# A change to a kernel

A Trainium2 kernel in raw Bass. Each change is traced through the code before it is run; then its result is given, and at the end why.

## The inputs

The reference program's inputs, by name, type and shape:

~~~text
x: float32 [4, 96, 56, 56]
L0_conv_w_qkv: float32 [144, 96]
L0_conv_w_proj: float32 [96, 48]
L0_conv_b_proj: float32 [96]
L1_conv_w_in: float32 [384, 96]
L1_conv_conv_w: float32 [192, 1, 3, 3]
L1_conv_conv_b: float32 [192]
L1_conv_x_proj_weight: float32 [8, 38, 192]
L1_conv_dt_projs_weight: float32 [8, 192, 6]
L1_conv_dt_projs_bias: float32 [8, 192]
L1_conv_A_logs: float32 [1536, 16]
L1_conv_Ds: float32 [1536]
L1_conv_ln_w: float32 [192]
L1_conv_ln_b: float32 [192]
L1_conv_w_out: float32 [96, 192]
L2_conv_w1: float32 [192, 96]
L2_conv_b1: float32 [192]
L2_conv_w2: float32 [96, 192]
L2_conv_b2: float32 [96]
L2_conv_ln_w: float32 [96]
L2_conv_ln_b: float32 [96]
L3_conv_in_proj_w: float32 [384, 96]
L3_conv_conv_w: float32 [192, 1, 3, 3]
L3_conv_conv_b: float32 [192]
L3_conv_x_proj_w: float32 [4, 38, 192]
L3_conv_dt_proj_w: float32 [4, 192, 6]
L3_conv_dt_proj_b: float32 [4, 192]
L3_conv_A_log: float32 [4, 192, 16]
L3_conv_Ds: float32 [4, 192]
L3_conv_ln_g: float32 [192]
L3_conv_ln_b: float32 [192]
L3_conv_c1_w: float32 [384, 192, 1, 1]
L3_conv_c1_b: float32 [384]
L3_conv_bn1_g: float32 [384]
L3_conv_bn1_b: float32 [384]
L3_conv_bn1_m: float32 [384]
L3_conv_bn1_v: float32 [384]
L3_conv_c2_w: float32 [384, 1, 3, 3]
L3_conv_c2_b: float32 [384]
L3_conv_bn2_g: float32 [384]
L3_conv_bn2_b: float32 [384]
L3_conv_bn2_m: float32 [384]
L3_conv_bn2_v: float32 [384]
L3_conv_c3_w: float32 [96, 384, 1, 1]
L3_conv_c3_b: float32 [96]
L3_conv_se1_w: float32 [48, 96]
L3_conv_se1_b: float32 [48]
L3_conv_se2_w: float32 [96, 48]
L3_conv_se2_b: float32 [96]
~~~

## The kernel

This version passes the check below. Parts that the changes do not touch are left out, as marked.

~~~python
from contextlib import ExitStack
import numpy as np
import concourse.bass as bass
from concourse import mybir
F32 = mybir.dt.float32
BF16 = mybir.dt.bfloat16
ALU = mybir.AluOpType
ACT = mybir.ActivationFunctionType
AX = mybir.AxisListType
H = W = 56
L = H * W
T = 448
NT = L // T
C = 96
NI = 4
class Chip:
    def __init__(self, nc, ctx, D):
        self.nc, self.D, self.names = nc, D, 0
        self.PS = ctx.enter_context(nc.psum_tensor("PS", [128, 8, 512], F32))
    def sb(self, ctx, name, shape, dt=F32):
        self.names += 1
        return ctx.enter_context(self.nc.sbuf_tensor(f"{name}_{self.names}", shape, dt))
    def sem(self, ctx, name):
        self.names += 1
        return ctx.enter_context(self.nc.semaphore(f"{name}_{self.names}"))
# ... lines 26 to 32 left out
class Sems:
    def __init__(self, chip, ctx):
        self.chip, self.ctx, self.held = chip, ctx, []
    def __call__(self, name):
        s = self.chip.sem(self.ctx, name)
        self.held.append(s)
        return s
    def zero(self):
        nums = sorted(s.num for s in self.held)
        runs = []
        for n in nums:
            if runs and runs[-1][1] == n:
                runs[-1][1] = n + 1
            else:
                runs.append([n, n + 1])
        for a, b in runs:
            self.chip.nc.all_engine_barrier(sems_to_clear=range(a, b))
def view(t, off, dims, parts=None):
    base = t[:] if not isinstance(t, bass.AP) else t
    p = list(base.ap[0])
    if parts is not None:
        p[1] = parts
# ... lines 55 to 88 stand in the diff
                            ("mean96", [C, C], F32), ("sel", [C, 16, 128], BF16), ("identb", [128, 128], BF16), ("nidentb", [128, 128], BF16),
                            ("nident", [128, 128], F32),
                            ("ones", [128, 128], F32), ("eps5", [128, 1], F32), ("one", [128, 1], F32),
                            ("mone", [128, 1], F32), ("lneps", [128, 1], F32)):
        K[name] = chip.sb(ctx, name, shape, dt)
    with ExitStack() as c2:
        sems = Sems(chip, c2)
        ld = sems("const_ld")
        wide = chip.sb(c2, "selw", [C, 16, 128])
        def sp(e):
            for name in ("ident", "gn", "blk", "mean96"):
                e.dma_start(K[name][:], D[name]).then_inc(ld, 16)
            e.dma_start(wide[:], D["sel"]).then_inc(ld, 16)
            e.wait_ge(ld, 80)
        def dve(e):
            e.memset(K["ones"][:], 1.0)
            e.memset(K["eps5"][:], 1e-5)
            e.memset(K["one"][:], 1.0)
            e.memset(K["mone"][:], -1.0)
            e.memset(K["lneps"][:], 13.815510557964274)
            e.wait_ge(ld, 80)
            e.tensor_copy(K["identb"][:], K["ident"][:])
            e.tensor_scalar(K["nident"][:], K["ident"][:], -1.0, None, ALU.mult)
            e.tensor_scalar(K["nidentb"][:], K["ident"][:], -1.0, None, ALU.mult)
            e.tensor_copy(K["sel"][:], wide[:])
# ... lines 114 to 119 left out
NG, NS = 3 * NI, 13 * NT
# ... lines 121 to 124 left out
def max_units(at):
    return range(at * 175 // NS, (at + 1) * 175 // NS)
def prep_items(at):
    return [f for f in range(PREP) if 3 * f // 2 + 1 == at]
def finish_item(at):
    if 35 <= at < 35 + 2 * NT:
        return ("scale" if (at - 35) % 2 == 0 else "add"), (at - 35) // 2
    return {9: ("out", 0), 22: ("recip", 0)}.get(at, (None, 0))
def bank7_uses():
# ... lines 134 to 147 left out
    last = None
    for g in range(NG):
        b, h = divmod(g, 3)
        for at in range(NS):
            if last is not None:
                use("comb", *last)
                last = None
            m = g * NS + at - 3
            if m >= 0 and m % 13 == 12:
                last = divmod(m // 13, NT)
            what, qc = finish_item(at)
            if g and what == "add":
                use("add", g - 1, qc)
            if h == 1 and b + 1 < NI:
                for f in prep_items(at):
# ... lines 163 to 170 left out
def attention(chip, K, D, src, dst, scr):
    PS = chip.PS
    scale = float(C) ** -0.5
    B7 = bank7_uses()
    with ExitStack() as ctx:
        sb = lambda n, s, d=F32: chip.sb(ctx, n, s, d)
# ... lines 177 to 179 left out
        xres, xg = sb("xres", [C, 2, L]), sb("xg", [C, L])
# ... lines 181 to 193 left out
        small = sb("small", [128, 8])
        s_, m_, v_, r_ = (small[0:C, i:i + 1] for i in range(4))
        pm = PS[0:C, 7, 0:1]
        sems = Sems(chip, ctx)
        w_ld, xg_ld = sems("w_ld"), sems("xg_ld")
        x_ld = [sems("x_ld") for _ in range(2)]
        ones, v_one = sems("ones"), sems("v_one")
        b7_full, b7_free = sems("b7_full"), sems("b7_free")
        gn_dve, gn_act = sems("gn_dve"), sems("gn_act")
# ... lines 203 to 211 left out
        def pe(e):
            def norm(b, f):
                k = B7["norm", b, f]
                if f == 1:
                    e.wait_ge(gn_dve, 4 * b + 1)
                    e.wait_ge(b7_free, k)
                    e.matmul(pm, K["gn"][:], s_, start=True, stop=True).then_inc(b7_full, 1)
                else:
                    e.wait_ge(gn_act, b + 1)
                    e.wait_ge(b7_free, k)
                    e.matmul(pm, K["gn"][:], v_, start=True, stop=True).then_inc(b7_full, 1)
            def qk(b, t):
                e.wait_ge(gn_dve, 4 * b + 4)
                e.wait_ge(b7_free, B7["qk", b, t])
                e.matmul(PS[0:C, 7, 0:T], wqk[:], xg[:, t * T:t * T + T], start=True, stop=True).then_inc(b7_full, 1)
            def values(b, t):
                k0, kn = KT[t]
                e.wait_ge(b7_free, B7["v", b, t])
                e.matmul(PS[0:kn, 7, 0:48], xg[:, k0:k0 + kn], wv[:], start=True, stop=True).then_inc(b7_full, 1)
# ... lines 231 to 247 left out
            def rows(g, i):
# ... lines 249 to 251 left out
                tiles = range(4 * i, min(4 * i + 4, 25))
# ... lines 253 to 257 left out
            def pv(m):
                g, at = divmod(m, NS)
# ... lines 260 to 286 left out
            last = None
            for g in range(NG):
# ... lines 289 to 293 left out
                for at in range(NS):
# ... lines 295 to 306 left out
                    if last is not None:
                        combine(*last)
                        last = None
# ... lines 310 to 313 left out
                    elif m >= 0 and m % 13 == 12:
                        pv(m)
                        last = divmod(m // 13, NT)
# ... lines 317 to 332 left out
        def act(e):
# ... lines 334 to 383 left out
            last = None
            for g in range(NG):
                b, h = divmod(g, 3)
                for at in range(NS):
# ... lines 388 to 393 left out
                    e.activation(Pr[0:kn, n % NPR, 0:nt, :], PS[0:kn, 2 * (n % 2):2 * (n % 2) + nt, 0:T], ACT.Exp,
                                 scale=scale).then_inc(s_exp, 1)
                    if last is not None:
                        combine(*last)
                        last = None
                    if n >= 3 and (n - 3) % 13 == 12:
                        out(n - 3)
                        last = divmod((n - 3) // 13, NT)
# ... lines 402 to 409 left out
        def dve(e):
            def prep(b, f):
                x = xg[:]
                if f == 0:
                    e.wait_ge(xg_ld, 16 * (b + 1))
                    e.reduce_sum(s_, x, axis=AX.X).then_inc(gn_dve, 1)
                elif f == 1:
                    e.wait_ge(b7_full, B7["norm", b, 1] + 1)
                    e.tensor_copy(m_, pm).then_inc(b7_free, 1)
                elif f == 2:
                    e.wait_ge(b7_free, B7["norm", b, 1] + 1)
                    e.tensor_scalar(x, x, m_, None, ALU.subtract).then_inc(gn_dve, 1)
                elif f == 5:
                    e.wait_ge(b7_free, B7["norm", b, 4] + 1)
                    e.reciprocal(s_, r_).then_inc(gn_dve, 1)
                elif f == 6:
                    e.wait_ge(gn_dve, 4 * b + 3)
                    e.tensor_scalar(x, x, s_, None, ALU.mult).then_inc(gn_dve, 1)
                elif 8 <= f < 8 + 2 * NT:
                    t = (f - 8) // 2
                    cols = slice(t * T, t * T + T)
                    if f % 2 == 0:
                        e.wait_ge(qk_hi, NT * b + t + 1)
                        e.tensor_tensor(rem[:, t % 2, :], PS[0:C, 7, 0:T], parts[0][:, cols],
                                        ALU.subtract).then_inc(b7_free, 1)
                    else:
                        e.wait_ge(qk_mid, NT * b + t + 1)
                        e.tensor_tensor(parts[2][:, cols], rem[:, t % 2, :], parts[1][:, cols],
                                        ALU.subtract).then_inc(qk_low, 1)
            def maximum(g, u):
# ... lines 440 to 442 left out
                e.tensor_reduce(mx[0:qn, t, i:i + 1], PS[0:qn, 5 + n % 2, 0:T], AX.X, ALU.max).then_inc(mx_red, 1)
            def negative(g):
                steps = 5 * g
                e.wait_ge(mx_red, 175 * (g + 1))
                e.tensor_reduce(mr[:], mx[:], AX.X, ALU.max).then_inc(summed, 1)
                e.wait_ge(summed, steps + 1)
                e.tensor_scalar(mr[:], mr[:], -1.0, None, ALU.mult).then_inc(summed, 1)
# ... lines 450 to 454 left out
                e.tensor_tensor(mr2[:], mr[:], nm[:, :, 0], ALU.subtract).then_inc(summed, 1)
# ... lines 456 to 458 left out
                e.tensor_tensor(nm[:, :, 2], mr2[:], nm[:, :, 1], ALU.subtract).then_inc(neg, 1)
            def finish(g, what, qc):
                b, h = divmod(g, 3)
                cols = slice(qc * T, qc * T + T)
                if what == "recip":
                    e.wait_ge(den_in, 16 * (g + 1))
                    e.reciprocal(dn[:], dn[:]).then_inc(recip, 1)
                elif what == "scale":
                    e.wait_ge(recip_in, 16 * (g + 1))
                    if g or qc >= 2:
                        back = divmod(g * NT + qc - 2, NT)
                        e.wait_ge(b7_full, B7["add", back[0], back[1]] + 1)
                    e.tensor_tensor(oh[:, qc % 2, :], ost[0:16, g % 2, cols], rb[:, cols], ALU.mult).then_inc(scaled, 1)
                elif what == "add":
                    x = xres[:, b % 2, cols]
                    e.wait_ge(b7_full, B7["add", g, qc] + 1)
                    if h == 0:
                        e.wait_ge(x_ld[b % 2], 16 * (b // 2 + 1))
                        e.scalar_tensor_tensor(out=x, in0=PS[0:C, 7, 0:T], scalar=bp[:], in1=x, op0=ALU.add,
                                               op1=ALU.add).then_inc(b7_free, 1)
                    else:
                        e.wait_ge(b7_free, B7["add", g - 1, qc] + 1)
                        e.tensor_tensor(x, PS[0:C, 7, 0:T], x, ALU.add).then_inc(b7_free, 1)
# ... lines 482 to 492 left out
            for g in range(NG):
                b, h = divmod(g, 3)
                for at in range(NS):
# ... lines 496 to 499 left out
                    if g:
                        finish(g - 1, what, qc)
                    for u in units:
                        maximum(g + 1, u)
                    if h == 1 and b + 1 < NI:
                        for f in prep_items(at):
# ... lines 506 to 508 left out
            finish(NG - 1, "recip", 0)
            for qc in range(NT):
                finish(NG - 1, "scale", qc)
                finish(NG - 1, "add", qc)
        def pool(e):
            e.memset(V[:], 1.0).then_inc(v_one, 1)
        def sp(e):
            def load_g(b):
                if b:
                    e.wait_ge(b7_full, B7["v", b - 1, 24] + 1)
                e.dma_start(xg[:], src[b]).then_inc(xg_ld, 16)
            def load(b):
                if b >= 2:
                    e.wait_ge(x_out[b % 2], 16 * NT * (b // 2))
                e.dma_start(xres[:, b % 2, :], src[b]).then_inc(x_ld[b % 2], 16)
            def stack(g):
# ... lines 525 to 530 left out
                for j, (a, c) in enumerate([(0, 0), (0, 1), (1, 0), (1, 1), (0, 2), (2, 0)]):
# ... lines 532 to 534 left out
            def finish(g, what, qc):
                b, h = divmod(g, 3)
                d0, d1 = scr[2 * (g % 2)], scr[2 * (g % 2) + 1]
                if what == "out":
                    e.wait_ge(b7_free, B7["comb", g, NT - 1] + 1)
                    e.dma_start(d0, ost[16:17, g % 2, :]).then_inc(den_out, 16)
                    e.wait_ge(den_out, 16 * (g + 1))
                    if g:
                        e.wait_ge(recip_out, 16 * g)
                    e.dma_start(dn[:], d0.rearrange("a (p f) -> (a p) f", p=112)).then_inc(den_in, 16)
                elif what == "recip":
                    e.wait_ge(recip, g + 1)
                    e.dma_start(d1.rearrange("a (p f) -> (a p) f", p=112), dn[:]).then_inc(recip_out, 16)
                    e.wait_ge(recip_out, 16 * (g + 1))
                    if g:
                        e.wait_ge(scaled, NT * g)
                    e.dma_start(rb[:], d1.broadcast_to([16, L])).then_inc(recip_in, 16)
                elif what == "add" and h == 2:
                    cols = slice(qc * T, qc * T + T)
                    e.wait_ge(b7_free, B7["add", g, qc] + 1)
                    e.dma_start(dst[b][:, cols], xres[:, b % 2, cols]).then_inc(x_out[b % 2], 16)
            for t, k in ((wqk, "wqk"), (wv, "wv"), (wp, "wp"), (bp, "bp"), (comb, "comb")):
                e.dma_start(t[:], D[k]).then_inc(w_ld, 16)
# ... lines 558 to 561 left out
            for g in range(NG):
# ... lines 563 to 569 left out
                for at in range(NS):
                    what, qc = finish_item(at)
                    if g:
                        finish(g - 1, what, qc)
# ... lines 574 to 576 left out
            finish(NG - 1, "out", 0)
            finish(NG - 1, "recip", 0)
            for qc in range(NT):
                finish(NG - 1, "add", qc)
            for b in range(2):
                e.wait_ge(x_out[b], 16 * NT * 2)
                e.wait_ge(x_ld[b], 32)
        chip.stage(pe, act, dve, pool, sp)
        sems.zero()
def pieces(order, j, w):
    j8 = 8 * j
    if order == 0:
        return [(j8 * w, [[w, 8], [1, 56]], 0, [[56, 8], [1, 56]])]
    if order == 1:
        return [(j8, [[1, 8], [w, 56]], 0, [[56, 8], [1, 56]])]
    step, n1 = (w + 1, 56 - j8) if order == 2 else (w - 1, j8 + 1)
    wrap = -56 if order == 2 else 56
    out = [(j8, [[1, 8], [step, n1]], 0, [[56, 8], [1, n1]])]
    if n1 < 56:
        out.append((j8 + wrap + n1 * step, [[1, 8], [step, 56 - n1]], n1, [[56, 8], [1, 56 - n1]]))
    return out
def run_dims(off, dims, rev):
    return (T - 1 - off, [[-s, n] for s, n in dims]) if rev else (off, dims)
def mirrored(off, dims, ro, rd):
    back = lambda o, ds: o + sum((k - 1) * s for s, k in ds)
    return back(off, dims), [[-s, k] for s, k in dims], T - 1 - back(ro, rd), rd
class Layer:
    def __init__(self, pre, ratio, scans, width, dup):
# ... lines 605 to 619 stand in the diff
        dy, dx = k // 3, k % 3
        x = pad[:, c, 8 * t + dy:8 * t + dy + 8, dx:dx + 56]
        if k == 0:
            e.tensor_scalar(o, x, cw[:, c, 0:1], None, ALU.mult).then_inc(done, 1)
        else:
# ... lines 625 to 688 stand in the diff
                    if t:
# ... lines 690 to 737 stand in the diff
                    e.dma_start(zd[pair, :, c - 3, t * T:t * T + T], zst[:, c - 3, :]).then_inc(z_out[c - 3], 16)
            for c in range(3):
# ... lines 740 to 745 stand in the diff
    NK, ratio = len(lay.scans), lay.ratio
    ON_DVE = 1 if ratio else 2
    NBS = 5 if ratio else 6
    HB, YB, XB = (3, 4, 7) if ratio else (2, 4, 7)
    NA, NW = (4, 3) if ratio else (2, 0)
    NQS = NK * NT
    NG = 16 * NQS
    NU = 3 * NG
    n = H * w
    X = PS[:, XB, 0:T]
    def use(q, what, c=0):
        return 7 * q + {"proj": 0, "delta": 1, "total": 4}[what] + c
    def tile(q):
        k, j = divmod(q, NT)
        order, rev = lay.scans[k]
        return k, j, order, rev, (NT - 1 - j if rev else j)
    with ExitStack() as ctx:
        sb = lambda n, s, d=F32: chip.sb(ctx, n, s, d)
# ... lines 764 to 784 left out
        sems = Sems(chip, ctx)
# ... lines 786 to 802 left out
        def pe(e):
# ... lines 804 to 813 left out
            def pre_delta(q, c):
                e.wait_ge(x_free, use(q, "delta", c))
                e.matmul(X, dw[:, q // NT % 2, c, :], dts[:], start=True, stop=True).then_inc(x_full, 1)
            def total(q, c):
# ... lines 818 to 822 left out
                e.matmul(X, K["ident"][:], du[:, s, c, :], start=True, stop=False)
                e.matmul(X, K["nident" if ratio else "ident"][:], w1[:, c, :], start=False, stop=False)
                e.wait_ge(logd, 3 * q + c + 1)
                e.matmul(X, K["ident"][:], logs(q)[:, c, :], start=False, stop=False)
                e.matmul(X, K["ident"][:], dl[:, s, c, :], start=False, stop=True).then_inc(x_full, 1)
# ... lines 828 to 839 left out
            def gather_n(g):
                q, nn = divmod(g, 16)
                for c in range(3):
# ... lines 843 to 848 left out
                    e.matmul(PS[:, YB + c, 0:T], K["ident"][:], Hc[:, g % NHC, c, :], start=False,
                             stop=(nn == 15)).then_inc(y_done, 1)
            def seed(q, c):
                k, j, order, rev, jj = tile(q)
# ... lines 853 to 872 left out
        def act(e):
            def gather(q, c):
                k, j, order, rev, jj = tile(q)
# ... lines 876 to 882 left out
            def keep_rows(q):
                if q:
                    e.wait_ge(rows_out, 32 * q)
                e.activation(rows[:], PS[0:64, XB, 0:T], ACT.Copy).then_inc(x_free, 1)
# ... lines 887 to 897 left out
            def positive(q, c):
                s, k = q % 2, q // NT
                e.activation(dl[:, s, c, :], X, ACT.Relu, bias=db[:, k, c:c + 1]).then_inc(x_free, 1)
            def expo(q, c):
                d = du[:, q % 2, c, :]
                e.wait_ge(x_free, use(q, "delta", c) + 1)
                e.activation(d, d, ACT.Exp, scale=-1.0).then_inc(expd, 1)
            def one_plus(q, c):
# ... lines 906 to 908 left out
                e.activation(w1[:, c, :], du[:, q % 2, c, :], ACT.Identity, bias=K["one"][:]).then_inc(onep, 1)
            def minus_w(q, c):
                e.wait_ge(onep, 3 * q + c + 1)
                e.activation(w1[:, c, :], w1[:, c, :], ACT.Identity, scale=-1.0, bias=K["one"][:]).then_inc(minus, 1)
            def loga(q, c):
# ... lines 914 to 916 left out
                e.activation(logs(q)[:, c, :], du[:, q % 2, c, :], ACT.Ln, bias=K["one"][:]).then_inc(logd, 1)
            def delta(q, c):
                e.wait_ge(x_full, use(q, "total", c) + 1)
                e.activation(dl[:, q % 2, c, :], X, ACT.Copy).then_inc(x_free, 1)
# ... lines 921 to 941 left out
            def merge(q, c):
                k, j, order, rev, jj = tile(q)
# ... lines 944 to 948 left out
            def decay(u):
# ... lines 950 to 954 left out
                e.activation(decay_at(u), dl[:, q % 2, c, :], ACT.Exp, scale=A[:, q // NT, c, nn:nn + 1]).then_inc(a_done, 1)
            def weight(u):
# ... lines 957 to 961 left out
                e.activation(PS[:, u % NW, 0:T], cs[:, q % 2, c, :], ACT.Tanh, scale=A2[:, q // NT, c, nn:nn + 1],
                             bias=K["lneps"][:]).then_inc(w_done, 1)
            def keep_psum(g):
                nn = g % 16
                e.wait_ge(h_done, ON_DVE * (g + 1))
                e.activation(st[:, nn, 0:ON_DVE], PS[:, HB:HB + ON_DVE, T - 1], ACT.Copy).then_inc(st_done, 1)
# ... lines 968 to 981 left out
            made = 0
# ... lines 983 to 1182 left out
class NormGate:
    def __init__(self, chip, sb, sems, K, yacc, w, zd, pair, lg, lb):
        self.PS, self.K, self.yacc, self.w = chip.PS, K, yacc, w
        self.src, self.lg, self.lb = zd[pair], lg, lb
        self.ysum, self.sqsum = sb("ysum", [128, 2, T]), sb("sqsum", [128, 2, T])
        self.sq, self.z = sb("sq", [128, 2, 3, T]), sb("z", [128, 2, 3, T])
        self.sd, self.rs = sb("sd", [112, 2, 8]), sb("rs", [112, 2, 8])
        self.wide = sb("wide", [112, 2, 4, 128])
        self.z_ld = [sems("z_ld") for _ in range(2)]
        self.summed, self.mean_mm, self.centred = sems("summed"), sems("mean_mm"), sems("centred")
        self.squared, self.sq_summed, self.var_mm = sems("squared"), sems("sq_summed"), sems("var_mm")
        self.rooted, self.inverse, self.widened = sems("rooted"), sems("inverse"), sems("widened")
        self.spread_mm, self.scaled, self.shifted, self.gated = (sems(n) for n in ("spread_mm", "scaled", "shifted", "gated"))
# ... lines 1196 to 1237 left out
    def act_root(self, e, t):
# ... lines 1239 to 1241 left out
        e.activation(self.sd[:, t % 2, :], self.PS[0:112, 6, 0:8], ACT.Sqrt,
                     bias=self.K["eps5"][0:112, :]).then_inc(self.rooted, 1)
# ... lines 1244 to 1288 left out
def tail1(chip, K, D, pair, src, dst, yacc, zd):
    PS, w = chip.PS, L1.width
    with ExitStack() as ctx:
        sb = lambda n, s, d=F32: chip.sb(ctx, n, s, d)
        wo, lg, lb = sb("wo", [128, 2, 3, C]), sb("lg", [128, 3]), sb("lb", [128, 3])
        xr, yo = sb("xr", [C, 4, T]), sb("yo", [C, 4, T])
        sems = Sems(chip, ctx)
# ... lines 1296 to 1298 left out
        x_ld, y_out = ([sems(s) for _ in range(4)] for s in ("x_ld", "y_out"))
        def pe(e):
            def out(t, i):
                u = 2 * t + i
                if u == 0:
                    e.wait_ge(w_ld, 32)
                e.wait_ge(norm.gated, t + 1)
                if u >= 4:
                    e.wait_ge(added, u - 3)
                for c in range(3):
                    a = e.matmul(PS[0:C, u % 4, 0:T], wo[:, i, c, :], norm.y(c, t), start=(c == 0), stop=(c == 2))
                a.then_inc(out_mm, 1)
            for r in range(NT + 3):
                if r < NT:
                    norm.pe_mean(e, r)
                if 0 <= r - 1 < NT:
                    norm.pe_var(e, r - 1)
                if r >= 3:
                    out(r - 3, 0)
                if 0 <= r - 1 < NT:
                    norm.pe_spread(e, r - 1)
                if r >= 3:
                    out(r - 3, 1)
        def act(e):
            e.wait_ge(l_ld, 32)
            for r in range(NT + 2):
                if r >= 2:
                    norm.act_shift(e, r - 2)
                if r < NT:
                    norm.act_square(e, r)
                if 0 <= r - 1 < NT:
                    norm.act_root(e, r - 1)
                    norm.act_widen(e, r - 1)
        def dve(e):
            def add(t, i):
                u = 2 * t + i
                s = u % 4
                e.wait_ge(out_mm, u + 1)
                e.wait_ge(x_ld[s], 16 * (u // 4 + 1))
                if u >= 4:
                    e.wait_ge(y_out[s], 16 * (u // 4))
                e.tensor_tensor(yo[:, s, :], PS[0:C, s, 0:T], xr[:, s, :], ALU.add).then_inc(added, 1)
            norm.dve_sum(e, 0)
            e.memset(wo[:], 0.0).then_inc(wo_zero, 1)
            e.wait_ge(l_ld, 32)
            for r in range(NT + 3):
                if r + 1 < NT:
                    norm.dve_sum(e, r + 1)
                if r < NT:
                    norm.dve_centre(e, r)
                if 0 <= r - 1 < NT:
                    norm.dve_inverse(e, r - 1)
                if r >= 4:
                    add(r - 4, 1)
                if 0 <= r - 1 < NT:
                    norm.dve_scale(e, r - 1)
                if r >= 3:
                    add(r - 3, 0)
            add(NT - 1, 1)
        def pool(e):
            for r in range(NT + 2):
                if r < NT:
                    norm.pool_sum(e, r)
                if r >= 2:
                    norm.pool_gate(e, r - 2)
# ... lines 1364 to 1392 left out
class Fold:
    def __init__(self, sb, sems, name, K, bias):
        self.K, self.bias = K, bias
        self.t, self.o = sb(name, [128, 4, 3]), sb(name + "o", [128, 2, 3])
        self.root, self.step = sems("root"), sems("step")
    def act(self, e):
        e.activation(self.o[:, 0], self.t[:, 3], ACT.Sqrt, bias=self.K["eps5"][:]).then_inc(self.root, 1)
    def dve(self, e):
        t, o = self.t, self.o
        e.wait_ge(self.root, 1)
        e.reciprocal(o[:, 1], o[:, 0]).then_inc(self.step, 1)
        e.wait_ge(self.step, 1)
        e.tensor_tensor(o[:, 0], o[:, 1], t[:, 0], ALU.mult).then_inc(self.step, 1)
        e.wait_ge(self.step, 2)
        e.tensor_tensor(o[:, 1], self.bias, t[:, 2], ALU.subtract).then_inc(self.step, 1)
        e.wait_ge(self.step, 3)
        e.tensor_tensor(o[:, 1], o[:, 1], o[:, 0], ALU.mult).then_inc(self.step, 1)
        e.wait_ge(self.step, 4)
        e.tensor_tensor(o[:, 1], o[:, 1], t[:, 1], ALU.add).then_inc(self.step, 1)
# ... lines 1412 to 1416 left out
def tail3(chip, K, D, pair, src, dst, yacc, zd):
    PS, w = chip.PS, L3.width
    NK = 2 * NT
    with ExitStack() as ctx:
        sb = lambda n, s, d=F32: chip.sb(ctx, n, s, d)
        lg, lb = sb("lg", [128, 3]), sb("lb", [128, 3])
        b1, b2 = sb("b1", [128, 3]), sb("b2", [128, 3])
        w1, cw, w3 = sb("w1", [128, 2, 3, 384]), sb("cw", [128, 3, 9]), sb("w3", [128, 3, C])
        diag = sb("diag", [128, 9, 128])
        c3b, s1w, s1b = sb("c3b", [C, 1]), sb("s1w", [C, 48]), sb("s1b", [48, 1])
        s2w, s2b = sb("s2w", [48, C]), sb("s2b", [C, 1])
        pad = sb("pad", [128, 3, 58, 58])
        cv = sb("cv", [128, 2, 3, T])
        acc = sb("acc", [128, 2, 3, T])
        t3, xr = sb("t3", [C, 2, L]), sb("xr", [C, L])
        sums, sm, s1, s2 = sb("sums", [C, 2, NT]), sb("sm", [C, 1]), sb("s1", [48, 1]), sb("s2", [C, 1])
        sems = Sems(chip, ctx)
# ... lines 1434 to 1436 left out
        l_ld, w1_zero, w1_ld, w_ld, x_ld = sems("l_ld"), sems("w1_zero"), sems("w1_ld"), sems("w_ld"), sems("x_ld")
        pad_zero, diag_ready = sems("pad_zero"), sems("diag_ready")
        full, drained, tapped = sems("full"), sems("drained"), sems("tapped")
# ... lines 1440 to 1447 left out
        def pe(e):
# ... lines 1449 to 1460 left out
            def tap(k):
# ... lines 1462 to 1465 left out
                for j in range(9):
                    dy, dx = j // 3, j % 3
# ... lines 1468 to 1506 left out
        def act(e):
            def drain(k, c):
                t = k % NT
                u = place[k, c]
                if u == 0:
                    e.wait_ge(pad_zero, 1)
                    e.wait_ge(folds[0].step, 5)
                if k >= NT:
                    e.wait_ge(tapped, 9 * tap_groups(min(k - NT + 1, NT - 1)))
                    e.wait_ge(relued, min(k - NT + 2, NT))
                e.wait_ge(full, u + 1)
                e.activation(pad[:, c, 1 + 8 * t:9 + 8 * t, 1:57], rows8(PS[:, u % 4, 0:T]), ACT.Relu,
                             scale=bn1[:, 0, c:c + 1], bias=bn1[:, 1, c:c + 1]).then_inc(drained, 1)
            def relu(k):
# ... lines 1521 to 1525 left out
                if k in PE_TAPS:
                    u = place[k, "tap"]
                    e.wait_ge(full, u + 1)
                    e.activation(cv[:, v, 2, :], PS[:, u % 4, 0:T], ACT.Relu, scale=bn2[:, 0, 2:3],
                                 bias=bn2[:, 1, 2:3]).then_inc(drained, 1)
                chunks = range(2 if k in PE_TAPS else 3)
                for c in chunks:
                    e.wait_ge(tapped, 9 * (tap_group(k, c) + 1))
                    a = e.activation(cv[:, v, c, :], acc[:, v, c, :], ACT.Relu, scale=bn2[:, 0, c:c + 1],
                                     bias=bn2[:, 1, c:c + 1])
                a.then_inc(relued, 1)
            def keep(k):
                i, t = divmod(k, NT)
                e.wait_ge(red_mm, k + 1)
                e.activation(t3[:, i, t * T:t * T + T], PS[0:C, 4, 0:T], ACT.Identity, bias=c3b[:],
                             accum_out=sums[:, i, t:t + 1]).then_inc(reduced, 1)
# ... lines 1542 to 1618 left out
        def pool(e):
            for r in range(NT + 2):
                if r < NT:
                    norm.pool_sum(e, r)
                if r == 0:
                    edges(e, pad, pad_zero)
                    e.wait_ge(w_ld, 112)
                    for k in range(9):
                        a = e.tensor_scalar(diag[:, k, :], K["ident"][:], cw[:, 2, k:k + 1], None, ALU.mult)
                    a.then_inc(diag_ready, 1)
                if 0 <= r - 2 < NT:
                    norm.pool_gate(e, r - 2)
# ... lines 1631 to 1654 left out
    for pair in range(2):
# ... lines 1656 to 1662 left out
QR, QC = 8, 14
# ... lines 1664 to 1668 left out
def window(i, j):
    r0, r1 = max(QR * i - 7, 0), min(QR * i + 14, 55)
    c0, c1 = max(QC * j - 7, 0), min(QC * j + 20, 55)
    return r0, r1 - r0 + 1, c0, c1 - c0 + 1
def key_blocks(i, j):
    r0, nr, _, w = window(i, j)
    if i == 0:
        full = [(q, w * (4 * q - 3), 4 * w) for q in (1, 2, 3)]
# ... lines 1677 to 1694 left out
def local(chip, K, D, src, dst, scr):
    PS = chip.PS
    order, ahead, counts = {}, {}, [0, 0, 0]
# ... lines 1698 to 1705 left out
    with ExitStack() as ctx:
        sb = lambda n, s, d=F32: chip.sb(ctx, n, s, d)
# ... lines 1708 to 1711 left out
        xg = sb("xg", [C, L])
# ... lines 1713 to 1717 left out
        S, R, E = sb("S", [112, 2, 616]), sb("R", [112, 2, 616]), sb("E", [112, 2, 616])
# ... lines 1719 to 1721 left out
        small = sb("small", [128, 8])
        s_, m_, v_, r_ = (small[0:C, i:i + 1] for i in range(4))
        sems = Sems(chip, ctx)
        w_ld, xg_ld, zeroed = sems("w_ld"), sems("xg_ld"), sems("zeroed")
        gn_dve, gn_act = sems("gn_dve"), sems("gn_act")
# ... lines 1727 to 1740 left out
        def bank(b, name):
            return {0: 7, 1: 5, 2: 6}[KINDS[name]] if b == 0 else 7
        def full(name):
# ... lines 1744 to 1748 left out
        def keys(i, j):
            r0, nr, c0, w = window(i, j)
            return slice(r0, r0 + nr), slice(c0, c0 + w)
        def pe(e):
            def before(b, what):
# ... lines 1754 to 1758 left out
                P = bank(b, name)
# ... lines 1760 to 1862 left out
        def act(e):
            def before(b, what):
# ... lines 1865 to 1872 left out
                P = bank(b, name)
# ... lines 1874 to 1898 left out
            def exponent(n):
# ... lines 1900 to 1908 left out
                e.activation(e8[:, s, :], m8[:, s, :], ACT.Exp, bias=nb[:, s:s + 1],
                             accum_out=den[:, s, 0:1]).then_inc(summed, 1)
# ... lines 1911 to 2073 left out
        def pool(e):
            def scale(b, u):
                c = NT * b + u
                cols = slice(u * T, u * T + T)
                e.wait_ge(rl_ld[c % 2], 32 * (c // 2 + 1))
                e.tensor_tensor(xn[:, b % 2, cols], xg[:, cols], rl[:, 1, c % 2, :], ALU.mult).then_inc(xn_ready, 1)
                e.tensor_tensor(xl[:, b % 2, cols], xl[:, b % 2, cols], rl[:, 0, c % 2, :], ALU.mult).then_inc(xl_ready, 1)
            def finish(g):
                e.wait_ge(biased, g + 1)
                e.wait_ge(xr_ld[g % 2], 16 * (g // 2 + 1))
                e.tensor_tensor(xr[:, g % 2, :], xr[:, g % 2, :], yo[:, g % 2, :], ALU.add).then_inc(y_ready, 1)
            def query(n):
                b, i, j = tile(n)
                if j == 0:
                    e.wait_ge(xn_ready, NT * b + i + 1)
                if n >= 4:
                    e.wait_ge(sim, n - 3)
                e.tensor_copy(qt[:, n % 4, :].rearrange("p (y x) -> p y x", x=QC),
                              grid(xn[:, b % 2, :])[:, QR * i:QR * i + QR, QC * j:QC * j + QC]).then_inc(q_ready, 1)
            for u in range(2):
                scale(0, u)
            for n in range(2):
                query(n)
            for r in range(STEPS + 14):
                b, s = divmod(r, NTL)
                if r + 2 < NT:
                    scale(0, r + 2)
                if b + 1 < NI and SCALE <= s < SCALE + NT:
                    scale(b + 1, s - SCALE)
                if r + 2 < STEPS:
                    query(r + 2)
                if band_step(r, 10) is not None:
                    finish(band_step(r, 10))
# ... lines 2107 to 2190 left out
def program(nc, D, x, out, stages=(0, 1, 2, 3)):
    with ExitStack() as ctx:
        chip = Chip(nc, ctx, D)
        K = prologue(chip, ctx, D)
        xd = x.rearrange("b c h w -> b c (h w)")
        od = out.rearrange("b c h w -> b c (h w)")
        zd = nc.dram_tensor("zscratch", (2, 128, 3, L), F32, kind="Internal").ap()
# ... lines 2198 to 2293 left out
    D = {n: nc.dram_tensor(f"in_{n}", a.shape, F32, kind="ExternalInput").ap() for n, a in arrays.items()}
# ... lines 2295 to 2304 left out
~~~

## The check

Each version is built for the chip and then run in the instruction-level simulator with its race detector on. The run must end, and the outputs must be finite and agree with the reference within bounds. A version can fail by a data race, a semaphore race, a deadlock, NaN or inf, wrong values, a read of memory that it has not written, or a refusal by the build. The simulator fills memory that was never written with NaN and refuses most reads of bytes that still belong to an earlier tile.

## Change 1, to the kernel above

~~~diff
--- before.py
+++ after.py
@@ -55,34 +55,6 @@
     return bass.AP(base.tensor, base.offset + off, [p] + [list(d) for d in dims])
 def rows8(ap):
     return ap.rearrange("p (a b) -> p a b", b=56)
-class Norm:
-    def __init__(self, chip, sems, K, small, bank):
-        self.PS, self.K, self.small = chip.PS, K, small
-        self.dv, self.mm, self.ac = sems("gn_dve"), sems("gn_mm"), sems("gn_act")
-        self.pm = self.PS[0:C, bank, 0:1]
-        self.s, self.m, self.v, self.r = (small[0:C, i:i + 1] for i in range(4))
-    def pe(self, e, k, gn):
-        e.wait_ge(self.dv, 5 * k + 1)
-        e.matmul(self.pm, gn, self.s, start=True, stop=True).then_inc(self.mm, 1)
-        e.wait_ge(self.ac, 2 * k + 1)
-        e.matmul(self.pm, gn, self.v, start=True, stop=True).then_inc(self.mm, 1)
-    def act(self, e, k, x, junk):
-        e.wait_ge(self.dv, 5 * k + 3)
-        e.activation(junk, x, ACT.Square, accum_out=self.v).then_inc(self.ac, 1)
-        e.wait_ge(self.mm, 2 * k + 2)
-        e.activation(self.r, self.pm, ACT.Sqrt, bias=self.K["eps5"][0:C, :]).then_inc(self.ac, 1)
-    def dve(self, e, k, x):
-        if k:
-            e.wait_ge(self.dv, 5 * k)
-        e.reduce_sum(self.s, x, axis=AX.X).then_inc(self.dv, 1)
-        e.wait_ge(self.mm, 2 * k + 1)
-        e.tensor_copy(self.m, self.pm).then_inc(self.dv, 1)
-        e.wait_ge(self.dv, 5 * k + 2)
-        e.tensor_scalar(x, x, self.m, None, ALU.subtract).then_inc(self.dv, 1)
-        e.wait_ge(self.ac, 2 * k + 2)
-        e.reciprocal(self.s, self.r).then_inc(self.dv, 1)
-        e.wait_ge(self.dv, 5 * k + 4)
-        e.tensor_scalar(x, x, self.s, None, ALU.mult).then_inc(self.dv, 1)
 def prologue(chip, ctx, D):
     K = {}
     for name, shape, dt in (("ident", [128, 128], F32), ("gn", [C, C], F32), ("blk", [128, 128], F32),
@@ -605,15 +577,9 @@
         self.pre, self.ratio, self.scans, self.width, self.dup = pre, ratio, scans, width, dup
 L1 = Layer("l1", False, [(0, False), (1, False), (0, True), (1, True), (2, False), (3, False), (2, True), (3, True)], 64, 8)
 L3 = Layer("l3", True, [(0, False), (0, True), (1, False), (1, True)], 56, 0)
-VT = [(0, 1, 2, 3, 5), (0, 1, 2, 3, 5), (0, 1, 3, 5)]
 def edges(e, pad, done):
     e.memset(view(pad, 0, [[58 * 58, 3], [57 * 58, 2], [1, 58]]), 0.0)
     e.memset(view(pad, 58, [[58 * 58, 3], [58, 56], [57, 2]]), 0.0).then_inc(done, 1)
-def diagonals(e, K, diag, cw, done):
-    for c in range(3):
-        for k in range(9):
-            a = e.tensor_scalar(diag[:, c, k, :], K["ident"][:], cw[:, c, k:k + 1], None, ALU.mult)
-    a.then_inc(done, 1)
 def taps(e, acc, pad, cw, c, t, done, group):
     o = rows8(acc)
     for k in range(9):
@@ -625,64 +591,91 @@
             e.wait_ge(done, 9 * group + k)
             e.scalar_tensor_tensor(out=o, in0=x, scalar=cw[:, c, k:k + 1], in1=o, op0=ALU.mult,
                                    op1=ALU.add).then_inc(done, 1)
+class SplitTaps:
+    RING = 4
+    def __init__(self, sb, sems, pad, cw):
+        self.tmp, self.acc = sb("tmp", [128, self.RING, T]), sb("pacc", [128, 2, T])
+        self.pad, self.cw = pad, cw
+        self.made, self.used = sems("made"), sems("used")
+    def act(self, e, c, t, g, j):
+        n = 9 * g + j
+        if n >= self.RING:
+            g0, j0 = divmod(n - self.RING, 9)
+            e.wait_ge(self.used, 8 * g0 + max(j0, 1))
+        x = self.pad[:, c, 8 * t + j // 3:8 * t + j // 3 + 8, j % 3:j % 3 + 56]
+        e.activation(rows8(self.tmp[:, n % self.RING, :]), x, ACT.Copy,
+                     scale=self.cw[:, c, j:j + 1]).then_inc(self.made, 1)
+    def pool(self, e, g):
+        acc = self.acc[:, g % 2, :]
+        for j in range(1, 9):
+            n = 9 * g + j
+            e.wait_ge(self.made, n + 1)
+            if j > 1:
+                e.wait_ge(self.used, 8 * g + j - 1)
+            e.tensor_tensor(acc, self.tmp[:, (n - 1) % self.RING, :] if j == 1 else acc, self.tmp[:, n % self.RING, :],
+                            ALU.add).then_inc(self.used, 1)
+    def done(self, g):
+        return 8 * g + 8
+FRONT_TAPS = ("DGDDGDD", "GDDGDDG", "DPDPGPP")
 def front(chip, K, D, lay, pair, src, xc, zd):
     PS, pre, w = chip.PS, lay.pre, lay.width
-    tiles = [(t, c) for c0 in (0, 3) for t in range(NT) for c in range(c0, c0 + 3)]
-    order = [(c, t) for c in range(3) for t in (0, 2, 1, 4, 3, 6, 5)]
+    tiles = [(t, c) for c in range(3) for t in range(NT)] + [(t, c) for t in range(NT) for c in range(3, 6)]
+    groups = {who: [(c, t) for c in range(3) for t in range(NT) if FRONT_TAPS[c][t] == who] for who in "DGP"}
     with ExitStack() as ctx:
         sb = lambda n, s, d=F32: chip.sb(ctx, n, s, d)
         win = sb("win", [C, 384])
         cw, cb = sb("cw", [128, 3, 9]), sb("cb", [128, 3])
-        diag = sb("diag", [128, 3, 9, 128])
+        diag = sb("diag", [128, 9, 128])
         xg = [sb(f"xg{i}", [C, L]) for i in range(2)]
         pad = sb("pad", [128, 3, 58, 58])
         zst = sb("zst", [128, 3, T])
-        acc = sb("acc", [128, 6, T])
+        acc = sb("acc", [128, 4, T])
         junk = sb("junk", [C, L], BF16)
-        small = sb("small", [128, 8])
+        small = sb("small", [C, 2, 4])
         sems = Sems(chip, ctx)
         w_ld = sems("w_ld")
         x_ld = [sems("x_ld") for _ in range(2)]
-        gnorm = Norm(chip, sems, K, small, 7)
+        gn_sum, gn_mm, gn_mean, gn_act, gn_done = (sems(s) for s in ("gn_sum", "gn_mm", "gn_mean", "gn_act", "gn_done"))
         pad_zero, diag_ready = sems("pad_zero"), sems("diag_ready")
         full, drained = sems("full"), sems("drained")
-        tapped, tap_free = sems("tapped"), sems("tap_free")
+        tapped, ready = sems("tapped"), sems("ready")
+        split = SplitTaps(sb, sems, pad, cw)
         z_out = [sems("z_out") for _ in range(3)]
         def image(c, t):
             return view(xc, c * H * w + 8 * t * w, [[w, 8], [1, 56]])
+        def rows_in(c, t):
+            return NT * c + min(t + 1, NT - 1) + 1
         def pe(e):
             for i in range(2):
-                gnorm.pe(e, i, K["gn"][:])
-            e.wait_ge(gnorm.dv, 10)
+                s, m, v, r = (small[:, i, j:j + 1] for j in range(4))
+                e.wait_ge(gn_sum, i + 1)
+                e.matmul(PS[0:C, 4 + i, 0:1], K["gn"][:], s, start=True, stop=True).then_inc(gn_mm, 1)
+                e.wait_ge(gn_act, 2 * i + 1)
+                e.matmul(PS[0:C, 6 + i, 0:1], K["gn"][:], v, start=True, stop=True).then_inc(gn_mm, 1)
+            e.wait_ge(gn_done, 4)
             e.wait_ge(w_ld, 48)
-            n = 0
-            for t, c in tiles:
+            for n, (t, c) in enumerate(tiles):
                 if n >= 4:
                     e.wait_ge(drained, n - 3)
                 for i in range(2):
                     a = e.matmul(PS[64 * i:64 * i + 64, n % 4, 0:T], win[:, 64 * c:64 * c + 64],
                                  xg[i][:, t * T:t * T + T], start=True, stop=True)
                 a.then_inc(full, 1)
-                n += 1
             e.wait_ge(diag_ready, 1)
-            for c, t in order:
-                if t in VT[c]:
-                    continue
+            for n, (c, t) in enumerate(groups["P"], len(tiles)):
                 e.wait_ge(drained, n - 3)
                 for k in range(9):
                     dy, dx = k // 3, k % 3
-                    a = e.matmul(PS[:, n % 4, 0:T], diag[:, c, k, :],
-                                 pad[:, c, 8 * t + dy:8 * t + dy + 8, dx:dx + 56], start=(k == 0), stop=(k == 8))
+                    a = e.matmul(PS[:, n % 4, 0:T], diag[:, k, :], pad[:, c, 8 * t + dy:8 * t + dy + 8, dx:dx + 56],
+                                 start=(k == 0), stop=(k == 8))
                 a.then_inc(full, 1)
-                n += 1
         def act(e):
-            for i in range(2):
-                gnorm.act(e, i, xg[i][:], junk[:])
-            e.wait_ge(pad_zero, 1)
-            n = 0
-            for t, c in tiles:
+            def drain(n):
+                t, c = tiles[n]
                 e.wait_ge(full, n + 1)
                 if c < 3:
+                    if n == 0:
+                        e.wait_ge(pad_zero, 1)
                     e.activation(pad[:, c, 1 + 8 * t:9 + 8 * t, 1:57], rows8(PS[:, n % 4, 0:T]),
                                  ACT.Copy).then_inc(drained, 1)
                 else:
@@ -690,48 +683,81 @@
                         e.wait_ge(z_out[c - 3], 16 * t)
                     e.activation(zst[:, c - 3, :], PS[:, n % 4, 0:T],
                                  ACT.Copy if lay.ratio else ACT.Silu).then_inc(drained, 1)
-                n += 1
-            v = 0
+            def finish(who, g):
+                c, t = groups[who][g]
+                if who == "D":
+                    e.wait_ge(tapped, 9 * (g + 1))
+                    x, done = acc[:, g % 4, :], ready
+                elif who == "G":
+                    e.wait_ge(split.used, split.done(g))
+                    x, done = split.acc[:, g % 2, :], ready
+                else:
+                    n = len(tiles) + g
+                    e.wait_ge(full, n + 1)
+                    x, done = PS[:, n % 4, 0:T], drained
+                e.activation(image(c, t), rows8(x), ACT.Silu, bias=cb[:, c:c + 1]).then_inc(done, 1)
+            for i in range(2):
+                s, m, v, r = (small[:, i, j:j + 1] for j in range(4))
+                e.wait_ge(gn_mean, i + 1)
+                e.activation(junk[:], xg[i][:], ACT.Square, bias=m, scale=-1.0, accum_out=v).then_inc(gn_act, 1)
+                e.wait_ge(gn_mm, 2 * i + 2)
+                e.activation(r, PS[0:C, 6 + i, 0:1], ACT.Sqrt, bias=K["eps5"][0:C, :]).then_inc(gn_act, 1)
             e.wait_ge(w_ld, 48)
-            for c, t in order:
-                if t in VT[c]:
-                    e.wait_ge(tapped, 9 * (v + 1))
-                    e.activation(image(c, t), rows8(acc[:, v % 6, :]), ACT.Silu,
-                                 bias=cb[:, c:c + 1]).then_inc(tap_free, 1)
-                    v += 1
-                else:
-                    e.wait_ge(full, n + 1)
-                    e.activation(image(c, t), rows8(PS[:, n % 4, 0:T]), ACT.Silu,
-                                 bias=cb[:, c:c + 1]).then_inc(drained, 1)
-                    n += 1
+            for n in range(3):
+                drain(n)
+            at, where = 3, finishes(groups)
+            for m in range(9 * len(groups["G"])):
+                g, j = divmod(m, 9)
+                c, t = groups["G"][g]
+                while at < rows_in(c, t):
+                    drain(at)
+                    at += 1
+                split.act(e, c, t, g, j)
+                if at < len(tiles):
+                    drain(at)
+                    at += 1
+                for who, k in where.get(m, []):
+                    finish(who, k)
+            for who, k in where["last"]:
+                finish(who, k)
         def dve(e):
             for i in range(2):
+                s, m, v, r = (small[:, i, j:j + 1] for j in range(4))
                 e.wait_ge(x_ld[i], 16)
-                gnorm.dve(e, i, xg[i][:])
+                e.reduce_sum(s, xg[i][:], axis=AX.X).then_inc(gn_sum, 1)
+                e.wait_ge(gn_mm, 2 * i + 1)
+                e.tensor_copy(m, PS[0:C, 4 + i, 0:1]).then_inc(gn_mean, 1)
+                e.wait_ge(gn_act, 2 * i + 2)
+                e.reciprocal(s, r).then_inc(gn_done, 1)
+                e.wait_ge(gn_done, 2 * i + 1)
+                e.wait_ge(gn_mean, i + 1)
+                e.tensor_scalar(xg[i][:], xg[i][:], m, s, ALU.subtract, ALU.mult).then_inc(gn_done, 1)
             e.wait_ge(w_ld, 48)
-            e.wait_ge(drained, 3 * NT)
-            v = 0
-            for c, t in order:
-                if t in VT[c]:
-                    if v >= 6:
-                        e.wait_ge(tap_free, v - 5)
-                    taps(e, acc[:, v % 6, :], pad, cw, c, t, tapped, v)
-                    v += 1
+            for g, (c, t) in enumerate(groups["D"]):
+                e.wait_ge(drained, rows_in(c, t))
+                if g >= 4:
+                    e.wait_ge(ready, finished_after(groups, "D", g - 4))
+                taps(e, acc[:, g % 4, :], pad, cw, c, t, tapped, g)
         def pool(e):
             edges(e, pad, pad_zero)
             e.wait_ge(w_ld, 48)
-            diagonals(e, K, diag, cw, diag_ready)
+            for k in range(9):
+                a = e.tensor_scalar(diag[:, k, :], K["ident"][:], cw[:, 2, k:k + 1], None, ALU.mult)
+            a.then_inc(diag_ready, 1)
+            for g in range(len(groups["G"])):
+                if g >= 2:
+                    e.wait_ge(ready, finished_after(groups, "G", g - 2))
+                split.pool(e, g)
             if lay.dup:
-                v = 0
+                e.wait_ge(ready, len(groups["D"]) + len(groups["G"]))
+                e.wait_ge(drained, len(tiles) + len(groups["P"]))
                 for c in range(3):
-                    v += len(VT[c])
-                    e.wait_ge(tap_free, v)
                     e.tensor_copy(view(xc, c * H * w + 56, [[w, 56], [1, 8]]), view(xc, c * H * w, [[w, 56], [1, 8]]))
         def sp(e):
+            for i in range(2):
+                e.dma_start(xg[i][:], src[2 * pair + i]).then_inc(x_ld[i], 16)
             for t, k in ((win, "win"), (cw, "cw"), (cb, "cb")):
                 e.dma_start(t[:], D[pre + k]).then_inc(w_ld, 16)
-            for i in range(2):
-                e.dma_start(xg[i][:], src[2 * pair + i]).then_inc(x_ld[i], 16)
             for n, (t, c) in enumerate(tiles):
                 if c >= 3:
                     e.wait_ge(drained, n + 1)
@@ -740,6 +766,21 @@
                 e.wait_ge(z_out[c], 16 * NT)
         chip.stage(pe, act, dve, pool, sp)
         sems.zero()
+def finishes(groups):
+    out, last = {}, 9 * len(groups["G"]) - 1
+    for who, step, late in (("D", 5.4, 4), ("G", 9, 4)):
+        for g in range(len(groups[who])):
+            m = int(step * (g + 1)) + late
+            out.setdefault(m if m <= last else "last", []).append((who, g))
+    out.setdefault("last", []).extend(("P", g) for g in range(len(groups["P"])))
+    return out
+def finished_after(groups, who, g):
+    where, n = finishes(groups), 0
+    for m in list(range(9 * len(groups["G"]))) + ["last"]:
+        for k in where.get(m, []):
+            n += k[0] != "P"
+            if k == (who, g):
+                return n
 NHC, NTR, NH = 3, 3, 3
 def scans(chip, K, D, lay, pair, xc, yacc, bcd):
     PS, pre, w = chip.PS, lay.pre, lay.width
~~~

### Trace

1. The hunks, in order.
- `Norm` is removed, with its semaphores dv, mm and ac.
- `VT` and `diagonals` are removed.
- `SplitTaps` is added: `tmp` [128,4,448], `pacc` [128,2,448], semaphores `made` and `used`.
- `FRONT_TAPS` and `groups` are added. `tiles` is reordered and `diag` becomes [128,9,128]. `acc` has 4 slots and `small` is [C,2,4].
- New semaphores are `gn_sum`, `gn_mm`, `gn_mean`, `gn_act`, `gn_done` and `ready`.
- PE: statistics go to banks 4 to 7, and projections and taps to banks 0 to 3.
- ACT: `drain`, `finish`, and a loop that mixes drains with `split.act`.
- DVE: fused normalisation, and taps that wait per tile. Pool: diagonals for c=2, `split.pool` and the duplicate columns. SP: x loads come first.
- `finishes` and `finished_after` are added.

2. Groups. "DGDDGDD", "GDDGDDG", "DPDPGPP" give:
- G = (0,1),(0,4),(1,0),(1,3),(1,6),(2,4), six groups.
- D = (0,0),(0,2),(0,3),(0,5),(0,6),(1,1),(1,2),(1,4),(1,5),(2,0),(2,2), eleven.
- P = (2,1),(2,3),(2,5),(2,6), four.
The total is 21 = 3·7. `tiles` has 21+21 = 42 entries, with channel c, tile t of the first half at index 7c+t. `rows_in(c,t)` counts through the tile below, so `rows_in(0,1)` = 3 and `rows_in(2,4)` = 20.

3. Statistics. `reduce_sum` writes s and PE waits `gn_sum` i+1. DVE copies m after `gn_mm` 2i+1, and ACT reads m as bias after `gn_mean` i+1. Square of m−x equals the centred square. PE's second matmul waits `gn_act` 2i+1, and Sqrt waits `gn_mm` 2i+2. The reciprocal overwrites s only after `gn_act` 2i+2, which follows both matmuls. The fused `tensor_scalar` waits `gn_done` 2i+1 and `gn_mean` i+1, so both pointer scalars have landed, and both are F32. `junk` is written twice by ACT; the wait on `gn_mm` 2 in between implies `gn_act` 1. `gn_done` reaches 4 before PE reads xg. Banks 4/6 and 5/7 are apart from 0 to 3. This part holds.

4. Does the `tmp` ring reuse a slot too soon? n=4 overwrites n=0: g0=0, j0=0, wait `used` 1, which is the add at j=1 that reads both n=0 and n=1. n=5 also waits `used` 1, and that add read slot 1. n=13 overwrites n=9 after `used` 8+1 = 9. n=53 overwrites n=49 (g0=5, j0=4) after `used` 44. Pool waits `made` n+1 each time, and its running sum waits `used` 8g+j-1. The ring is closed.

5. Accumulators and `ready`. D finishes fall at m = 9,14,20,25,31,36,41,47,52, with D9 (58) and D10 in "last". G finishes fall at 13,22,31,40,49 and "last". All `ready` increments come from ACT in that order, which `finished_after` counts; G0 gives 2. Pool's group 2 waits `ready` 2 before reusing `pacc` slot 0. DVE's g=4 waits D0's count, 1.

6. Is there a cycle? ACT at n=22 waits `used` 17, which needs Pool in group 2, hence G0's finish at m=13, already issued. At n=31 it waits `used` 25, needing G1's finish at m=22. D8 on DVE needs D4 at m=31 and is finished at m=52. D0 at m=9 needs `drained` 2, long met. DVE's (2,2) needs 18 drains, while ACT has done 18 by about m=14. P tiles n=42..45 wait `drained` 39..42. No cycle appears.

7. Z stores: ACT waits `z_out` 16t before rewriting a slot, and SP waits `drained` n+1, so that traffic is ordered. The pool duplicate waits `ready` 17 and `drained` 46, which covers all 21 images.

8. Operands. A `Copy` activation with a [128,1] scale takes the pointer form that the Trainium skill's ScalarE page describes. Pool touches only SBUF. Space: `diag` falls from 13824 to 4608 bytes, `acc` by 3584, and `tmp` plus `pacc` add 10752, so there is no growth.

9. Who orders `pad` for its new reader? Before the change ACT only wrote `pad`; PE and DVE read it. Now `split.act` reads it on ACT:
`x = self.pad[:, c, 8 * t + j // 3:8 * t + j // 3 + 8, j % 3:j % 3 + 56]`.
The borders come from Pool, and `if n == 0: e.wait_ge(pad_zero, 1)` covers them. `cw` is covered by `e.wait_ge(w_ld, 48)`. The interior rows come from ACT's own `drain`, ending `.then_inc(drained, 1)`. DVE reads the same rows behind `e.wait_ge(drained, rows_in(c, t))`. On ACT the line is only `while at < rows_in(c, t): drain(at)`, a Python count of issued drains with no semaphore wait.

10. First trip. Drains 0, 1, 2 are issued for c=0 and write pad rows 1-8, 9-16 and 17-24. `at` is 3 and `rows_in(0,1)` is 3, so the while loop adds nothing. `split.act(e,0,1,0,0)` has n=0, below RING, so it waits on nothing. It reads rows 8 to 15, written by drains 0 and 1. Does another wait stand in? Drain 2 waits `full` 3, but PE waits on `drained` only for n ≥ 4, so `full` 3 says nothing of drain 1's completion. Drain 3 after it waits `full` 4, again without a drain behind it.

11. Later trips. j=3..5 read rows 9-16, from drain 1; j=6..8 read rows 10-17, which include drain 2's row 17. `full` k+1 for tile k implies `drained` k-3, so chained waits come to cover old drains by accident, but j=0 on the first trip has no such cover.

12. Does ACT's in-order queue close it? The Trainium skill's Vector page reports a same-engine read-after-write with no semaphore going stale, including a ScalarE accumulator output used as the next op's scale, and says the compiler treats such a dependency as needing a semaphore. FIFO issue is not completion. The kernel's own ACT code agrees: `minus_w` waits `onep` before reading `w1`, which ACT itself wrote, and `expo` also waits. So the read in step 10 is unordered with the writes of drains 0 and 1.

13. Weighing. The rings, the `ready` counts, the space and the progress of all engines hold. The one hole is ACT reading `pad` after its own drains with no wait on `drained`, and it is present on every schedule from the first `split.act`. It should be reported as a data race on `pad`, before any value is compared. The remaining doubt is whether the detector counts accesses of one engine as ordered.

Verdict before the run: it fails with a data race (chance of passing: 10 in 100).

### Result

The version failed with a data race.

~~~text
RaceCondition: Single-core race (core 0)
READ(pad_88) without proper synchronization with prior op WRITE(pad_88) which is Activation instruction #1513, but this READ is only synchronized with Activation instructions through #1512.
Prior Instruction I-21987 : ACT Activation wait:S[pad_zero_101]>=1 out=[dt.float32@pad_88_set+59:[[10092, 128], [58, 8], [1, 56]]] in=[dt.float32@PS_set:[[4096, 128], [1, 448]], 0, 1, 0] func=ActivationFunctionType.Copy  update:S[drained_104]++1
Current Instruction I-21992 : ACT Activation out=[dt.float32@tmp_107_set:[[1792, 128], [1, 448]]] in=[dt.float32@pad_88_set+464:[[10092, 128], [58, 8], [1, 56]], 0, dt.float32@cw_83_set:[[27, 128], [1, 1]], 0] func=ActivationFunctionType.Copy  update:S[made_109]++1
~~~

## Trying a fix

Steps 9 and 10 found it: the write at `pad_88_set+59` is drain 0 (`drained_104`), the read at `+464` is row 8 in `split.act` (`made_109`). ACT needs `rows_in(c, t)` completions before each group; the loop's `j == 0` serves all nine taps.

~~~diff
--- before.py
+++ after.py
@@ -713,4 +713,6 @@
                     drain(at)
                     at += 1
+                if j == 0:
+                    e.wait_ge(drained, rows_in(c, t))
                 split.act(e, c, t, g, j)
                 if at < len(tiles):
~~~

All drains counted by `rows_in(c, t)` are issued before the wait, by the `while` loop or earlier, so ACT waits only on its own issued work and no cycle arises. Each group then reads three completed row tiles or the border. No buffer or count changes. The remaining risk is a second fault hidden behind this one, perhaps in the `used` or `ready` counts, which steps 4 and 5 found sound. Chance of passing: 88 in 100.

The patched version passed the check.

The run confirms that a wait on `drained` closes the reported race, and the check met no second fault behind it; the patched version was not run on a chip. It cures the fault. The wait asks for more than the first taps need: taps 0 to 5 stay within rows 8t to 8t+8, so for t below 6 they also wait for the drain of tile t+1, which only taps 6 to 8 read. A wait split between j = 0 and j = 6, which was not tried, would ask for tile t+1 only where it is read.

## Why change 1 failed

The deciding rule, which the message bears out, is that issue order on one engine is not completion. Before the change the readers of `pad` sat on other engines, behind `e.wait_ge(drained, 3 * NT)` on DVE and `e.wait_ge(drained, n - 3)` on PE. For the chip the matter is unclear: the Trainium skill's VectorE page measured stale same-engine reads, but one intervening DVE op removed them, and here drain 2 stands between drain 1 and the read.

The trace in hindsight. The trace's forecast was right, by the right cause: step 10 found the unguarded read and step 12 supplied the rule. Recounted and agreeing: the group sizes 6, 11 and 4, the finish points in step 5, `used` 17 and 25 in step 6, 4608 and 10752 bytes in step 8. The remark "`expo` also waits" in step 12 leans on a writer of `du` that is left out; `minus_w` alone carries the point. The first result settles step 13's doubt: the detector does not count a read after a write on the same engine as ordered by issue alone. The patched version, which keeps the rings, `ready` counts and normalisation, bears out steps 3 to 8 in the simulator.

To carry over. When work is moved onto the engine that produced its input, check for a semaphore wait, direct or through another engine's waits, or an explicit drain, that covers the completion of that engine's own writes. A Python counter of issued instructions, such as `while at < rows_in(c, t)`, settles the order of issue and says nothing of completion.
